# A change to a kernel

A Trainium2 kernel in raw Bass. Each change is traced through the code before it is run; then its result is given, and at the end why.

## The inputs

From the reference program:

~~~python
kernel_name = 'mk_adaln_ffn_d1_seqx_r8_489a11'
~~~

The reference program's inputs, by name, type and shape:

~~~text
x: float32 [8, 128, 256]
cond_2048: float32 [8, 256]
L0_cond_ada_w: float32 [256, 1536]
L0_cond_ada_b: float32 [1536]
L0_cond_qkv_w: float32 [256, 6144]
L0_cond_qkv_b: float32 [6144]
L0_cond_out_w: float32 [2048, 256]
L0_cond_out_b: float32 [256]
L0_cond_ffn_w1: float32 [256, 1024]
L0_cond_ffn_b1: float32 [1024]
L0_cond_ffn_w2: float32 [1024, 256]
L0_cond_ffn_b2: float32 [256]
L0_ffn_W_fc: float32 [1024, 256]
L0_ffn_W_proj: float32 [256, 1024]
~~~

## The kernel

This version passes the check below. Parts that the changes do not touch are left out, as marked.

~~~python
from contextlib import ExitStack
import concourse.bass as bass
from concourse import mybir
F32 = mybir.dt.float32
F32R = mybir.dt.float32r
BF16 = mybir.dt.bfloat16
ALU = mybir.AluOpType
ACT = mybir.ActivationFunctionType
AX = mybir.AxisListType
P = 128
B = 8
D = 256
KD = D // P
H = 16
HG = 4
NG = H // HG
SQ = 4
NQ = B // SQ
# ... lines 19 to 21 left out
UG = NQ * HG
NU = NG * UG
# ... lines 24 to 36 left out
BQ, BK, BV, BS, BO, BY = 0, 1, 2, 3, 4, 6
def adaln_block(nc, x, cond, ada_w, ada_b, qkv_w, qkv_b, out_w, out_b, ffn_w1, ffn_b1, ffn_w2, ffn_b2,
                w_fc, w_proj, out):
    ctx = ExitStack()
    with ctx:
        def sb(name, shape, dt=F32):
            return ctx.enter_context(nc.sbuf_tensor(name, shape, dt))
        def sem(name):
            return ctx.enter_context(nc.semaphore(name))
        xt = sb("xt", [P, B, D])
        xr = sb("xr", [P, B, D])
        yT = sb("yT", [P, KD, B * P])
        xfull = sb("xfull", [P, KD, TQ])
        x_hi = sb("x_hi", [P, KD, B * P], F32R)
        x_lo = sb("x_lo", [P, KD, B * P], F32R)
# ... lines 52 to 72 left out
        vals = nc.alloc_sbuf_tensor_at("vals", [P, B, HG * P], F32, offset=hid_at)
# ... lines 74 to 101 left out
        t_w = sb("t_w", [P, NG, 2 * PIECE], BF16)
        condT = sb("condT", [P, KD, B])
        bias = sb("bias", [P, NBIAS])
        ada = sb("ada", [P, NA, B])
        ident = sb("ident", [P, P])
        ident_bf = sb("ident_bf", [P, P], BF16)
        neg_half = sb("neg_half", [P, SQ])
        stats = sb("stats", [P, 2 * B, 6])
        mv = sb("mv", [P, 2 * B, 2])
        var_eps = sb("var_eps", [P, 2 * B])
        rstd = sb("rstd", [P, 2 * B])
        scratch = sb("scratch", [P, SQ])
        ones = sb("ones", [P, 2])
        root = sb("root", [P, B])
        rms_eps = sb("rms_eps", [P, 1])
        rms = sb("rms", [P, B])
        xn = prob[:, :, :, :].rearrange("p a s t -> p (a s t)").rearrange("p (s d) -> p s d", s=SQ)
        rows = t_up[:, :].bitcast(F32)
        crow, arow, brow = rows[0:B, 0:D], rows[0:NA, D:D + P], rows[0:NBIAS - NA, D + P:D + 2 * P]
        ada_w1 = hbuf[:, :, :]
        ada_w2 = t_w[:, :, :].rearrange("p g n -> p (g n)").bitcast(F32).rearrange("p (k n) -> p k n", k=KD)
        xT = xr[:, :, :].rearrange("p (k a) d -> p k (a d)", k=KD)
        raw_w1 = raw_qk[:, :, :].rearrange("p a b -> p (a b)")
        xn2 = raw_qk[:, 2:4, :].rearrange("p a b -> p (a b)").rearrange("p (s d) -> p s d", s=SQ)
# ... lines 126 to 137 left out
        w2T = wqk_lo[:, :, :].rearrange("p a b -> p (a b)")
        bank = [ctx.enter_context(nc.psum_tensor(f"bank{n}", [P, TQ], F32)) for n in range(8)]
        cond_in, arow_in, bias_in, ada1_in, ada2_in = (
            sem(n) for n in ("cond_in", "arow_in", "bias_in", "ada1_in", "ada2_in"))
        x0_in, x1_in = [sem("x0a_in"), sem("x0b_in")], sem("x1_in")
        st0_done, mv0_done, ve0_done, rstd0_done = (sem(n) for n in ("st0_done", "mv0_done", "ve0_done", "rstd0_done"))
        scale_bias = sem("scale_bias")
        wqk0_in = sem("wqk0_in")
        wqk_in, wv_in, wo_in, tern_in = sem("wqk_in"), sem("wv_in"), sem("wo_in"), sem("tern_in")
        w1_in, w2_in, out_done_dma = sem("w1_in"), sem("w2_in"), sem("out_stored")
        zeroed, ident_set, half_set = sem("zeroed"), sem("ident_set"), sem("half_set")
        small_t, small_cp = sem("small_t"), sem("small_cp")
        ada_mm, ada_ready = sem("ada_mm"), sem("ada_ready")
        st_done, mv_done, ve_done, rstd_done, xn_done, xt_done = (
# ... lines 152 to 158 stand in the diff
        w1_h, w1_l, w2_h, w2_l = (sem(n) for n in ("w1_h", "w1_l", "w2_h", "w2_l"))
        q_mm, k_mm, s_mm, t_mm, v_mm, pv_mm, out_mm = (
            sem(n) for n in ("q_mm", "k_mm", "s_mm", "t_mm", "v_mm", "pv_mm", "out_mm"))
        exp_done, p_done, v_done, o_h, o_l = (sem(n) for n in ("exp_done", "p_done", "v_done", "o_h", "o_l"))
        q0_done, k0_done, q1_done, k1_done = (sem(n) for n in ("q0_done", "k0_done", "q1_done", "k1_done"))
        p1_mm, p2_mm, p3_mm, p4_mm, p5_mm, p6_mm, p7_mm = (sem(f"p{n}_mm") for n in range(1, 8))
        p1_cp, u2_cp, u3_cp = sem("p1_cp"), sem("u2_cp"), sem("u3_cp")
        xc_raw, xc_h, xc_l = sem("xc_raw"), sem("xc_h"), sem("xc_l")
        ws_raw, ws_h, ws_l = sem("ws_raw"), sem("ws_h"), sem("ws_l")
        max_done, rinv_done, y_acc = (sem(n) for n in ("max_done", "rinv_done", "y_acc"))
        norm_done = sem("norm_done")
        t_cast, t_summed, t_scaled, t_thrd, t_cmp, t_q, t_done = (
            sem(n) for n in ("t_cast", "t_summed", "t_scaled", "t_thrd", "t_cmp", "t_q", "t_done"))
        gate_mul, gated, gt_mm, xraw_mm, xT_done = (
            sem(n) for n in ("gate_mul", "gated", "gt_mm", "xraw_mm", "xT_done"))
        f1_mm, gelu_done, h_h, h_l, f2_mm, f2_gated, x3_done = (
            sem(n) for n in ("f1_mm", "gelu_done", "h_h", "h_l", "f2_mm", "f2_gated", "x3_done"))
        wt_mm, w1T_done, w2T_done = sem("wt_mm"), sem("w1T_done"), sem("w2T_done")
        relu_done, scaled, last_done = sem("relu_done"), sem("scaled"), sem("last_done")
        z_mm, r_done, r_h, r_l, sq_done, sq_sum, sum_mm, y3_mm, fin = (
            sem(n) for n in ("z_mm", "r_done", "r_h", "r_l", "sq_done", "sq_sum", "sum_mm", "y3_mm", "fin"))
        ones_set, root_done, rms_done, eps_set = sem("ones_set"), sem("root_done"), sem("rms_done"), sem("eps_set")
        block = ctx.enter_context(nc.Block())
        qkv_v = qkv_w.rearrange("(k p) (s g n) -> g s p k n", p=P, s=3, g=NG)
        out_v = out_w.rearrange("(g a p) d -> g p a d", g=NG, a=HG)
        w2_v = ffn_w2.rearrange("(n c p) d -> n p c d", n=2, p=P)
        fc_v = w_fc.rearrange("(g n p) d -> g p n d", g=NG, p=P)
        proj_v = w_proj.rearrange("(m p) (g c) -> g p m c", p=P, g=NG)
        BE = BO + 1
        PAIR_AT = {4: 0, 0: 1, 1: 2, 2: 3}
        V_AT = {3: ((4, BQ), (5, BK), (6, BQ), (7, BE)), 5: ((0, BQ), (1, BK)), 6: ((2, BQ),), 7: ((3, BK),)}
        V_LAST = {3: ((4, BQ), (5, BK)), 4: ((6, BE),), 5: ((7, BE),)}
# ... lines 191 to 193 left out
        ON_SCALAR = (3, 5)
        BACK = ((BE, BK), (BE, BO))
        Y3 = (2, 3, 4, 5, 7, 2, 3, 6)
        V_FIRST = (BV, BO, BO + 1, BY)
        def v_count(G, b):
            return UG * G + (b + 1 if b >= SQ else UG + b + 1)
        def group_units(G, js):
            for j in js:
                yield (G, j) if j < UG else (G + 1, j - UG)
        def pair_head(G, j):
            return (G + 1, 0) if j == 4 else (G, PAIR_AT[j])
        def head(G, a):
            return HG * G + a
        def pair(G, a):
# ... lines 208 to 213 stand in the diff
            if quad == 1:
                return hid_hi[:, c, :], hid_lo[:, c, :]
            if c < 4:
                return tuple(t[:, c, :] for t in w1_chunks)
            return tuple(t[:, c % 2, :] for t in (wv_chunks if c < 6 else wo_chunks))
        @block.sync
        def _(sp):
            for h in range(2):
                s = slice(h * SQ // 2, (h + 1) * SQ // 2)
                sp.dma_start(xt[:, s, :], x[s].rearrange("b t d -> t b d")).then_inc(x0_in[h], 16)
            sp.dma_start(ada_w1, ada_w[:, 0:2 * D].rearrange("(k p) n -> p k n", p=P)).then_inc(ada1_in, 16)
            sp.wait_ge(x0_in[1], 16)
            for s in range(2):
                sp.dma_start(raw_qk[:, s * KD:(s + 1) * KD, 0:P], qkv_v[0, s][:, :, 0:P]).then_inc(wqk0_in, 16)
            sp.dma_start(raw_v[:, :, :], qkv_v[0, 2]).then_inc(wv_in, 16)
            for s in range(2):
                sp.dma_start(raw_qk[:, s * KD:(s + 1) * KD, P:HG * P], qkv_v[0, s][:, :, P:HG * P]).then_inc(wqk_in, 16)
            sp.dma_start(xt[:, SQ:B, :], x[SQ:B].rearrange("b t d -> t b d")).then_inc(x1_in, 16)
            sp.dma_start(ada_w2, ada_w[:, 2 * D:6 * D].rearrange("(k p) n -> p k n", p=P)).then_inc(ada2_in, 16)
            sp.dma_start(raw_o[:, :, :], out_v[0]).then_inc(wo_in, 16)
            sp.dma_start(raw_w2[:, :].rearrange("p (c d) -> p c d", c=NC // 2), w2_v[0]).then_inc(w2_in, 16)
            sp.dma_start(t_raw[:, 0, :].rearrange("p (n d) -> p n d", n=2), fc_v[0]).then_inc(tern_in, 16)
            sp.dma_start(t_raw[:, 1, :].rearrange("p (m c) -> p m c", m=2), proj_v[0]).then_inc(tern_in, 16)
            with sp.Fori(0, NG - 1) as G:
                sp.wait_ge(wv_l, KD * G + KD)
                sp.nop(nofuse=True)
                sp.dma_start(raw_v[:, :, :], qkv_v[bass.ds(G + 1, 1), 2].rearrange("a p k n -> p (a k) n")).then_inc(wv_in, 16)
                sp.wait_ge(wqk_l, HG * G + HG)
                sp.nop(nofuse=True)
                for s in range(2):
                    sp.dma_start(raw_qk[:, s * KD:(s + 1) * KD, :],
                                 qkv_v[bass.ds(G + 1, 1), s].rearrange("a p k n -> p (a k) n")).then_inc(wqk_in, 16)
                sp.wait_ge(wo_l, 2 * G + 2)
                sp.nop(nofuse=True)
# ... lines 248 to 254 stand in the diff
                             fc_v[bass.ds(G + 1, 1)].rearrange("g p n d -> p (g n) d")).then_inc(tern_in, 16)
# ... lines 256 to 262 stand in the diff
            sp.dma_start(raw_w2[:, :].rearrange("p (c d) -> p c d", c=NC // 2), w2_v[1]).then_inc(w2_in, 16)
            for b in (0, 1, 2, 3, 4, 5, 7):
                if b < B - 1:
                    sp.wait_ge(fin, b + 1)
                else:
                    sp.wait_ge(last_done, 1)
                sp.dma_start(out[b], xr[:, b, :]).then_inc(out_done_dma, 16)
            sp.wait_ge(out_done_dma, 16 * B)
        @block.gpsimd
        def _(pool):
            nc.gpsimd.memset(ident[:, :], 0.0).then_inc(zeroed, 1)
            nc.gpsimd.memset(neg_half[:, :], -0.5).then_inc(half_set, 1)
            pool.wait_ge(zeroed, 1)
            nc.gpsimd.affine_select(out=ident[:, :], in_=ident[:, :], compare_op=ALU.not_equal, fill=1.0,
                                    base=0, pattern=[[-1, P]], channel_multiplier=1).then_inc(ident_set, 1)
# ... lines 278 to 316 left out
            def ternary_values(G):
                pool.wait_ge(t_q, G + 1)
                dst = t_w[:, G, :] if isinstance(G, int) else t_w[:, bass.ds(G, 1), :].rearrange("p g n -> p (g n)")
# ... lines 320 to 333 left out
            def unit(G, j, last=False):
                if j == 4 and not last:
# ... lines 336 to 342 left out
                if j == 2:
                    if last:
# ... lines 345 to 347 left out
                if last:
# ... lines 349 to 358 left out
                    if j == 7:
                        pool.wait_ge(xn_done, 3)
# ... lines 361 to 381 left out
            pool.wait_ge(xn_done, 2)
# ... lines 383 to 388 left out
            with pool.Fori(0, NG - 1) as G:
# ... lines 390 to 395 left out
            for j in range(2, UG):
                unit(NG - 1, j, last=True)
            rstd_of(3)
            nc.gpsimd.memset(rms_eps[:, :], RMS_EPS).then_inc(eps_set, 1)
            pool.wait_ge(scaled, 1)
            nc.gpsimd.tensor_tensor(xr[:, B - 1, :], h2[:, 1, 0:D], xt[:, B - 1, :], ALU.add).then_inc(last_done, 1)
        @block.scalar
        def _(act):
            def hi_part(hi, raw, hi_sem):
                nc.scalar.activation(hi, raw, ACT.Copy).then_inc(hi_sem, 1)
            def wkeep_v(k, loaded):
                act.wait_ge(wv_in, loaded)
                hi_part(wv_hi[:, k, :], raw_v[:, k, :], wv_h)
            def wqk_hi_part(a, loaded, loads=wqk_in):
                act.wait_ge(loads, loaded)
                hi_part(wqk_hi[:, :, a * P:(a + 1) * P], raw_qk[:, :, a * P:(a + 1) * P], wqk_h)
            def wo_hi_part(n, loaded):
                act.wait_ge(wo_in, loaded)
# ... lines 414 to 425 stand in the diff
                hi_part(x_hi[:, 0, cols(quad)], xf[:, 0, :], xs_hi)
                act.wait_ge(mod_d, e + 1)
                hi_part(x_hi[:, 1, cols(quad)], xfull[:, 1, :], xs_hi)
# ... lines 429 to 435 stand in the diff
                    m.then_inc(full, 1)
                    act.wait_ge(full, 1)
                    hi_part(x_hi[:, k, SQ // 2 * P:SQ * P], xq0[:, k, SQ // 2 * P:SQ * P], hi)
            def biased_hi(hi, psum, at, ready, count, hi_sem):
                act.wait_ge(ready, count)
                act.nop(nofuse=True)
                nc.scalar.activation(hi, psum, ACT.Identity, bias=bias[:, bass.ds(at, 1)]).then_inc(hi_sem, 1)
            def keep_v(b, count, src=BV):
                act.wait_ge(v_mm, count)
                act.nop(nofuse=True)
                nc.scalar.activation(vals[:, b, :], bank[src][:, :], ACT.Copy).then_inc(v_done, 1)
            def scaled_k(dst, psum, a, ready, count, done):
                act.wait_ge(ready, count)
                act.nop(nofuse=True)
                nc.scalar.activation(dst, psum, ACT.Identity, bias=kbias[:, bass.ds(a, 1)], scale=SCALE).then_inc(done, 1)
            def keep_k0(a, count):
                scaled_k(kT[:, :], bank[BK][:, :], (HG * (NG - 1) if a == HG - 1 else 0) + a, k_mm, count, k0_done)
            def keep_q1(a, G, count):
                act.wait_ge(q_mm, count)
                nc.scalar.activation(q1T[:, a, :], bank[BQ][:, :], ACT.Identity,
                                     bias=bias[:, HG * G + QB + a:HG * G + QB + a + 1]).then_inc(q1_done, 1)
            def keep_k1(a, G, count):
                scaled_k(k1T[:, a, :], bank[BV][:, :], HG * G + a, k_mm, count, k1_done)
            def copy_p1(G, a):
                act.wait_ge(p1_mm, pair(G, a))
                act.nop(nofuse=True)
                nc.scalar.activation(p1, bank[BQ][:, :], ACT.Copy).then_inc(p1_cp, 1)
            def copy_u2(G, a):
                act.wait_ge(p6_mm, pair(G, a))
                act.nop(nofuse=True)
                nc.scalar.activation(u2, bank[BQ][:, :], ACT.Copy).then_inc(u2_cp, 1)
            def copy_u3(G, a):
                scaled_k(u3[:, :], bank[BQ][:, :], HG * G + a, p7_mm, pair(G, a), u3_cp)
            def pair_k0(G, a):
                scaled_k(kT[:, :], bank[BQ][:, :], HG * G + a, p4_mm, pair(G, a), k0_done)
# ... lines 471 to 475 left out
            def exps(i, j, seqs):
                for s in seqs:
                    e = nc.scalar.activation(prob[:, j % 2, s, :], bank[BS][:, s * P:(s + 1) * P], ACT.Exp,
                                             bias=negmax[:, j % 2, s:s + 1],
                                             accum_out=rowsum[:, j % 2, s:s + 1])
                if SQ - 1 in seqs:
                    e.then_inc(exp_done, 1)
            def o_hi_part(G, j):
                biased_hi(head_output(j)[0][:, :], bank[BO][:, :], HG * G + VB + j % HG, pv_mm, UG * G + j + 1, o_h)
            def before(G, j):
                return (G, j - 1) if j else (G - 1, UG - 1)
# ... lines 487 to 491 left out
                hi_part(w2_hi[:, n * TQ:(n + 1) * TQ], raw_w2[:, n % 2 * TQ:(n % 2 + 1) * TQ], w2_h)
            def cast_ternary(loaded):
                act.wait_ge(tern_in, loaded)
                nc.scalar.activation(t_bf[:, :], t_raw[:, :, :].rearrange("p a b -> p (a b)"), ACT.Copy).then_inc(t_cast, 1)
            def keep_p(i):
                act.wait_ge(t_mm, i + 1)
                nc.scalar.activation(probT[:, :, :].rearrange("p s t -> p (s t)"), bank[BV][:, :], ACT.Copy).then_inc(p_done, 1)
            def unit(G, j, last=False):
                i = UG * G + j
                pair_unit = j in PAIR_AT and not last
                if last and j >= UG - 2:
                    keep_p(i - 1)
                if j == 4 and not last:
                    for k in range(KD):
# ... lines 506 to 513 stand in the diff
                    keep_v(7, v_count(G, 7), BE)
                exps(i, j, range(2, SQ))
                if last and j == 2:
                    keep_k0(HG - 1, 7)
                    w2_hi_part(0)
                    w2_hi_part(1)
                if pair_unit:
                    copy_u3(*pair_head(G, j))
# ... lines 522 to 530 stand in the diff
                if not last:
                    if j in (5, 6, 7):
                        wqk_hi_part(WS_AT[j], 32 * G + 64)
                    if j in WS_AT:
                        ws_hi_part(G + 1, WS_AT[j])
                for b, src in vs[2:]:
                    keep_v(b, v_count(G, b), src)
                if pair_unit:
                    pair_k0(*pair_head(G, j))
                if j == 1:
                    wo_hi_part(0, 16 * G + 16)
                    cast_ternary(32 * G + 32)
                if j == 2:
                    wo_hi_part(1, 16 * G + 16)
                    if not last:
                        wqk_hi_part(0, 32 * G + 64)
                if last:
# ... lines 548 to 551 left out
            for src, at, n in ((qkv_b, QB, 3 * H), (out_b, OB, KD), (ffn_b1, F1B, NC), (ffn_b2, F2B, KD)):
                act.dma_start(brow[at - NA:at - NA + n, :], src.rearrange("(n p) -> n p", p=P)).then_inc(bias_in, 16)
            act.wait_ge(small_t, 1)
            nc.scalar.activation(condT[:, :, :], bank[7][:, 0:KD * B].rearrange("p (k b) -> p k b", k=KD), ACT.Copy).then_inc(small_cp, 1)
# ... lines 556 to 568 left out
            nc.scalar.activation(xT[:, 0, cols(0)], bank[BE][:, :], ACT.Copy).then_inc(xT_done, 1)
# ... lines 570 to 589 left out
            with act.Fori(0, NG - 1) as G:
                for g, j in group_units(G, range(2, UG + 2)):
                    unit(g, j)
            for j in range(2, UG):
                unit(NG - 1, j, last=True)
            modulate(2, SHIFT2, SCALE2, bank[0:2])
            keep_p(NU - 1)
            act.wait_ge(half_set, 1)
            nc.scalar.activation(scratch[:, :], neg_half[:, :], ACT.Gelu)
            def ffn1_gelu(quad, c):
# ... lines 600 to 605 left out
                if n == 0:
                    o_hi_part(NG - 1, UG - 1)
# ... lines 608 to 679 left out
            act.wait_ge(y3_mm, B)
            act.wait_ge(rms_done, 2)
            nc.scalar.activation(h2[:, 1, 0:D], bank[Y3[B - 1]][:, 0:D], ACT.Copy, scale=rms[:, B - 1:B]).then_inc(scaled, 1)
            act.wait_ge(fin, B - 1)
            act.dma_start(out[B - 2], xr[:, B - 2, :]).then_inc(out_done_dma, 16)
        @block.vector
        def _(dve):
            nc.vector.memset(yT[:, :, :], 0.0).then_inc(y_acc, 1)
            dve.wait_ge(ident_set, 1)
            nc.vector.tensor_copy(ident_bf[:, :], ident[:, :]).then_inc(ident_set, 1)
            def rows_of(e, s):
                if e < NQ:
                    return xt[:, e * SQ + s, :]
                return bank[BACK[e - NQ][s // 2]][:, s % 2 * D:(s % 2 + 1) * D]
# ... lines 694 to 698 left out
                for s in range(SQ):
                    m = nc.vector.bn_aggr(mv[:, e * SQ + s, :], stats[:, e * SQ + s, :])
                m.then_inc(mv_done, 1)
            def normalise(e):
                dve.wait_ge(mv_done, e)
                dve.wait_ge(rstd_done, e)
                if e == 1:
                    dve.wait_ge(xt0_done, 2 * KD)
                if e > 1:
                    dve.wait_ge(xt_done, e - 1)
                if e == NQ:
                    dve.wait_ge(w1_l, 4)
                xn_e = xn2 if e >= NQ else xn1
                for s in range(SQ):
# ... lines 713 to 718 stand in the diff
                dve.wait_ge(x0_in[h], 16)
                for s in range(s0, s0 + SQ // 2):
                    m = nc.vector.bn_stats(stats[:, s, :], xt[:, s, :])
                m.then_inc(st0_done, 1)
                dve.wait_ge(st0_done, h + 1)
                for s in range(s0, s0 + SQ // 2):
                    m = nc.vector.bn_aggr(mv[:, s, :], stats[:, s, :])
                m.then_inc(mv0_done, 1)
            def normalise_half(h):
                dve.wait_ge(mv0_done, h + 1)
                dve.wait_ge(rstd0_done, h + 1)
                for s in range(h * SQ // 2, (h + 1) * SQ // 2):
                    nc.vector.tensor_scalar(xn[:, s, :], xt[:, s, :], mv[:, s, 0:1], rstd[:, s:s + 1],
# ... lines 732 to 743 stand in the diff
                split_lo(quad, KD * e)
# ... lines 745 to 751 stand in the diff
                    m.then_inc(full, 1)
                    dve.wait_ge(full, 1)
                    nc.vector.tensor_copy(x_hi[:, k, 0:SQ // 2 * P], xq0[:, k, 0:SQ // 2 * P]).then_inc(hi, 1)
                dve.wait_ge(hi1_d, 1)
                dve.wait_ge(hi1_a, 1)
                x_lo_part(0, 1, xq0)
                dve.wait_ge(hi0_d, 1)
                dve.wait_ge(xs_hi, 1)
                x_lo_part(0, 0, xq0)
            def x_lo_part(quad, k, xf=xfull):
                nc.vector.tensor_tensor(x_lo[:, k, cols(quad)], xf[:, k, :], x_hi[:, k, cols(quad)].bitcast(F32),
                                        ALU.subtract).then_inc(xs_lo, 1)
            def split_lo(quad, count):
                for k in range(KD):
# ... lines 766 to 773 left out
            def biased(dst, src, at, done):
                nc.vector.tensor_scalar(dst, src, bias[:, at:at + 1], None, ALU.add).then_inc(done, 1)
            def keep_q0(a, G, count):
                dve.wait_ge(q_mm, count)
                biased(qT[:, :], bank[BQ][:, :], HG * G + QB + a, q0_done)
# ... lines 779 to 784 left out
            def joined(dst, src, at, part, done):
                nc.vector.scalar_tensor_tensor(out=dst, in0=src, scalar=bias[:, bass.ds(at, 1)], in1=part,
                                               op0=ALU.add, op1=ALU.add).then_inc(done, 1)
            def pair_q0(G, a):
                dve.wait_ge(p1_cp, pair(G, a))
                dve.wait_ge(p2_mm, pair(G, a))
                joined(qT[:, :], bank[BK][:, :], HG * G + QB + a, p1, q0_done)
            def pair_k1(G, a):
                dve.wait_ge(u3_cp, pair(G, a))
                dve.wait_ge(p5_mm, pair(G, a))
                nc.vector.scalar_tensor_tensor(out=k1T[:, a, :], in0=bank[BE][:, :], scalar=SCALE, in1=u3[:, :],
                                               op0=ALU.mult, op1=ALU.add).then_inc(k1_done, 1)
            def pair_q1(G, a):
                dve.wait_ge(p3_mm, pair(G, a))
                joined(q1T[:, a, :], bank[BE][:, :], HG * G + QB + a, u2, q1_done)
# ... lines 800 to 813 left out
            def o_lo_part(G, j):
                hi, lo = head_output(j)
                dve.wait_ge(o_h, UG * G + j + 1)
                nc.vector.scalar_tensor_tensor(out=lo[:, :], in0=bank[BO][:, :], scalar=bias[:, bass.ds(HG * G + VB + j % HG, 1)],
                                               in1=hi[:, :].bitcast(F32), op0=ALU.add, op1=ALU.subtract).then_inc(o_l, 1)
            def before(G, j, n):
                return (G, j - n) if j >= n else (G - 1, UG + j - n)
            def gate_y(quad):
                dve.wait_ge(y_acc, NQ * NG + quad)
# ... lines 823 to 825 left out
            def add_x(quad):
                if quad:
                    dve.wait_ge(xT1_in, 16 * KD * SQ)
# ... lines 829 to 831 left out
                for c in range(KD):
                    dve.wait_ge(gate_mul, KD * quad + c + 1)
                    nc.vector.tensor_tensor(yT[:, c, cols(quad)], yT[:, c, cols(quad)], xT[:, c, cols(quad)], ALU.add).then_inc(gated, 1)
            def accumulate(i, G, quad, last=False):
                dve.wait_ge(out_mm, i + 1)
                dve.wait_ge(y_acc, NQ * G + quad + 1)
                for c in range(KD):
                    y = yT[:, c, cols(quad)]
                    if last:
# ... lines 841 to 863 left out
            def unit(G, j, last=False):
                i = UG * G + j
                first, second = (isinstance(i, int) and i == n for n in range(2))
                pair_unit = j in PAIR_AT and not last and not first and not second
                end = last and j >= UG - 2
                if not first and not second:
                    o_lo_part(*before(G, j, 2))
                dve.wait_ge(s_mm, i + 1)
                nc.vector.tensor_reduce(negmax[:, j % 2, :], bank[BS][:, :].rearrange("p (s t) -> p s t", s=SQ),
# ... lines 873 to 875 left out
                if last and j == 3:
# ... lines 877 to 881 left out
                if last and j == UG - 1:
                    normalise(2)
                if last and j == UG - 2:
                    dve.wait_ge(gt_mm, 1)
                    stats_of(2)
                dve.wait_ge(exp_done, i + 1)
# ... lines 888 to 892 left out
                if last and j == 2:
                    keep_q0(HG - 1, NG - 1, 7)
                if j == 5:
                    accumulate(i - 2, G, 0, last)
                if last and j == 5:
# ... lines 898 to 901 left out
                if j == (2 if last else 3):
                    ternary_scale(G, free=last)
                if j == 3 and not last:
                    ternary_compare(G, 1)
                if last and j == 3:
                    dve.wait_ge(norm_done, i + 1)
                if j == (3 if last else 4):
# ... lines 909 to 918 left out
            def ada_part(n, c0, c1, src):
                dve.wait_ge(scale_bias, 1)
                dve.wait_ge(ada_mm, 1 + SQ * n)
                nc.vector.tensor_tensor(ada[:, c0:c1, :], src[:, c0 * B:c1 * B].rearrange("p (c b) -> p c b", b=B),
                                        bias[:, c0:c1].unsqueeze(2).broadcast_to([P, c1 - c0, B]), ALU.add).then_inc(ada_ready, 1)
# ... lines 924 to 926 left out
            nc.vector.tensor_copy(xT[:, 1, cols(0)], bank[BS][:, :]).then_inc(xT1_done, 1)
# ... lines 928 to 937 left out
            keep_qk1(0, 0, 3, BQ, BK)
            x_sums()
            keep_qk1(1, 0, 4, BE, BY)
# ... lines 941 to 944 left out
            keep_qk1(2, 0, 6, BE, BY)
            with dve.Fori(0, NG - 1) as G:
                for g, j in group_units(G, range(2, UG + 2)):
                    unit(g, j)
            for j in range(2, UG):
                unit(NG - 1, j, last=True)
            o_lo_part(NG - 1, UG - 2)
# ... lines 952 to 977 left out
            for c in range(NC):
                if c == 0:
                    o_lo_part(NG - 1, UG - 1)
                h_lo_part(0, c)
                if c == 1:
                    accumulate(NU - 1, NG - 1, 1, last=True)
# ... lines 984 to 1077 left out
        def _(pe):
# ... lines 1079 to 1087 left out
            def qk_products(a, G, quad, banks=(BQ, BK), last=False):
                pe.wait_ge(wqk_l, HG * G + a + 1)
                project(bank[banks[0]], 0, a, quad).then_inc(q_mm, 1)
                if last:
# ... lines 1092 to 1101 left out
            def pair_p1(G, a):
                pe.wait_ge(wqk_l, head(G, a) + 1)
                product(BQ, "raw", 0, a, "raw", (0, 0), start=True).then_inc(p1_mm, 1)
            def pair_p2(G, a):
                product(BK, "raw", 1, a, "raw", (1, 0), start=True).then_inc(p2_mm, 1)
            def pair_p6(G, a):
# ... lines 1108 to 1110 left out
                product(BQ, "sum", 1, a, "sum", 1).then_inc(p6_mm, 1)
            def pair_p5_begun(G, a):
# ... lines 1113 to 1115 left out
                nc.tensor.matmul(bank[BE][:, :], ws_hi[:, 0, s], xc_hi[:, 0, :], start=True, stop=False, skip_group_check=True)
            def pair_p5_ended(G, a):
                s = slice(a * P, (a + 1) * P)
                nc.tensor.matmul(bank[BE][:, :], ws_hi[:, 0, s], xc_lo[:, 0, :], start=False, stop=False, skip_group_check=True)
                nc.tensor.matmul(bank[BE][:, :], ws_lo[:, 0, s], xc_hi[:, 0, :], start=False, stop=True,
                                 skip_group_check=True).then_inc(p5_mm, 1)
            def pair_p7(G, a):
                pe.wait_ge(u2_cp, pair(G, a))
                product(BQ, "sum", 2, a, "sum", 2).then_inc(p7_mm, 1)
            def pair_p4(G, a):
                pe.wait_ge(u3_cp, pair(G, a))
                product(BQ, "raw", 3, a, "sum", 3).then_inc(p4_mm, 1)
            def pair_p3(G, a):
                pe.wait_ge(k1_done, head(G, a) + 1)
                product(BE, "sum", 3, a, "raw", (1, 1)).then_inc(p3_mm, 1)
# ... lines 1131 to 1134 left out
            def scores(G, j):
# ... lines 1136 to 1139 left out
                if not (isinstance(G, int) and UG * G + j == 0):
                    pe.wait_ge(exp_done, UG * G + j)
                for s in range(SQ):
                    t = slice(s * P, (s + 1) * P)
                    m = nc.tensor.matmul(bank[BS][:, t], q[:, t], k[:, t], start=True, stop=True)
                m.then_inc(s_mm, 1)
            def transpose_p(i, j):
                pe.wait_ge(norm_done, i + 1)
                for s in range(SQ):
                    m = nc.tensor.transpose(bank[BV][:, s * P:(s + 1) * P], prob[:, j % 2, s, :], ident[:, :])
                m.then_inc(t_mm, 1)
            def pv(G, j):
                a, quad = j % HG, j // HG
                pe.wait_ge(p_done, UG * G + j + 1)
                if isinstance(G, int) and UG * G + j == NU - 2:
                    pe.wait_ge(o_l, NU - 2)
                pe.wait_ge(v_done, UG * G + SQ * (quad + 1))
                for s in range(SQ):
# ... lines 1158 to 1164 stand in the diff
                    pe.wait_ge(wo_l, 2 * G + 1 + a // 2)
                    if a == 0:
                        pe.wait_ge(y_acc, NQ * G + quad + 1)
# ... lines 1168 to 1177 stand in the diff
                    out_half(G, j, c)
            def before(G, j, n):
                return (G, j - n) if j >= n else (G - 1, UG + j - n)
            def pair_unit(G, j):
                i, (g, a) = UG * G + j, pair_head(G, j)
                scores(G, j)
                if j == 4:
                    pe.wait_ge(v_done, v_count(G, 6))
                if j == 0:
                    pe.wait_ge(v_done, v_count(G - 1, 2))
                pair_p1(g, a)
                transpose_p(i - 1, (j - 1) % 2)
                if j == 0:
                    pe.wait_ge(v_done, v_count(G - 1, 3))
                pair_p2(g, a)
                pair_p6(g, a)
                pv(*before(G, j, 1))
                if j == 4:
                    pe.wait_ge(v_done, v_count(G, 7))
                pair_p5_begun(g, a)
# ... lines 1198 to 1206 stand in the diff
                scores(G, j)
                transpose_p(i - 1, (j - 1) % 2)
                if j == 3:
                    pe.wait_ge(q1_done, head(G, 3) + 1)
                if j == 5:
                    pe.wait_ge(q0_done, head(G + 1, 0) + 1)
                    pe.wait_ge(k0_done, head(G + 1, 0) + 1)
                if j > 5:
                    pe.wait_ge(v_done, v_count(G, j - 6))
                first, *others = V_AT[j]
                v_block(VG, *first)
                if others:
                    v_block(VG, *others.pop(0))
                out_product(*before(G, j, 2))
                pv(*before(G, j, 1))
# ... lines 1222 to 1230 left out
            def last_unit(j, extra=None):
                G, i = NG - 1, UG * (NG - 1) + j
# ... lines 1233 to 1236 left out
                if j == 3:
                    v_block(G, 4, BQ)
                    v_block(G, 5, BK)
                if j == 4:
                    pe.wait_ge(q1_done, head(G, 2) + 1)
                    v_block(G, 6, BE)
                if j == 5:
                    pe.wait_ge(v_done, v_count(G, 6))
                    v_block(G, 7, BE)
                if j == UG - 2:
                    pe.wait_ge(v_done, v_count(G, 5))
                    qk_products(HG - 1, G, 1, (BQ, BV), last=True)
                    extra()
                if j == UG - 2:
                    pe.wait_ge(o_l, UG * G + j - 1)
                    pv(*before(G, j, 1))
                out_product(*before(G, j, 2))
# ... lines 1254 to 1262 stand in the diff
                        pe.wait_ge(x1_in, 16)
                    else:
                        pe.wait_ge(x0_in[s // 2], 16)
                    m = nc.tensor.transpose(dst[:, s * P:(s + 1) * P], xt[:, quad * SQ + s, k * P:(k + 1) * P], ident[:, :])
                return m
            def transpose_raw(quad, dst):
                for k in range(KD):
                    m = transpose_raw_half(quad, k, dst[k])
                m.then_inc(xraw_mm, 1)
            def keep_awake(n):
                for _ in range(n):
                    nc.tensor.matmul(bank[BQ][:, 0:P], ident[:, :], ident[:, :], start=True, stop=True)
            pe.wait_ge(ident_set, 1)
            keep_awake(5)
            pe.wait_ge(cond_in, 16)
            for k in range(KD):
                m = nc.tensor.transpose(bank[7][:, k * B:(k + 1) * B], crow[:, k * P:(k + 1) * P], ident[0:B, 0:B])
            m.then_inc(small_t, 1)
            pe.wait_ge(arow_in, 16)
            nc.tensor.transpose(bank[6][:, 0:NA], arow, ident[0:NA, 0:NA]).then_inc(small_t, 1)
            def ada_product(c0, c1, w, dst):
                at = 0 if w is ada_w1 else GATE1
                for c in range(c0, c1):
                    for k in range(KD):
                        m = nc.tensor.matmul(dst[:, c * B:(c + 1) * B], w[:, k, (c - at) * P:(c - at + 1) * P],
                                             condT[:, k, :], start=k == 0, stop=k == KD - 1)
                m.then_inc(ada_mm, 1)
            def transpose_x(e, dst):
                src = xn2 if e >= NQ else xn1
                pe.wait_ge(xn_done, e + 1)
                for k in range(KD):
                    for s in range(SQ):
                        m = nc.tensor.transpose(dst[k][:, s * P:(s + 1) * P], src[:, s, k * P:(k + 1) * P], ident[:, :])
                m.then_inc(xt_done, 1)
            def transpose_first(seqs, k):
                dst = bank[6:8] if seqs[0] else (bank[BV], bank[BO])
                for s in seqs:
                    if s < SQ - 1:
                        pe.wait_ge(xn0_done, s + 1)
                    else:
# ... lines 1303 to 1315 stand in the diff
            def first_qk():
                dsts = (bank[BQ], bank[BK])
                pe.wait_ge(wqk_h, 1)
                for k in (1, 0):
                    if k:
                        pe.wait_ge(hi1_d, 1)
                        pe.wait_ge(hi1_a, 1)
                    else:
                        pe.wait_ge(hi0_d, 1)
                        pe.wait_ge(xs_hi, 1)
                    for w in (wqk_hi, wqk_lo):
                        if w is wqk_lo:
                            pe.wait_ge(wqk_l, 1)
                        for n in range(2):
# ... lines 1330 to 1332 left out
                nc.tensor.transpose(bank[4][:, 0:NBIAS - NA], brow, ident[0:NBIAS - NA, 0:NBIAS - NA]).then_inc(small_t, 1)
# ... lines 1334 to 1339 left out
            def first_values():
                for k in range(KD):
                    pe.wait_ge(wv_h, k + 1)
                    for part in (x_hi, x_lo):
                        nc.tensor.matmul(bank[BV][:, :], part[:, k, 0:P], wv_hi[:, k, :], start=k == 0 and part is x_hi, stop=False)
# ... lines 1345 to 1373 left out
            qk_products(1, 0, 1, (BE, BY))
# ... lines 1375 to 1381 left out
            qk_products(2, 0, 1, (BE, BY))
            pe.wait_ge(ada_ready, 2)
            with pe.Fori(0, NG - 1) as G:
                for g, j in group_units(G, range(2, UG + 2)):
                    unit(g, j)
            def transpose_y(quad):
                for c in range(KD):
                    pe.wait_ge(gated, KD * quad + c + 1)
                    for s in range(SQ):
                        m = nc.tensor.transpose(bank[BACK[quad][s // 2]][:, (s % 2) * D + c * P:(s % 2) * D + (c + 1) * P],
                                                yT[:, c, cols(quad, s)], ident[:, :])
                m.then_inc(gt_mm, 1)
            def transpose_y0():
                pe.wait_ge(v_done, UG * NG)
# ... lines 1396 to 1398 left out
            out_product(NG - 1, UG - 2)
# ... lines 1400 to 1432 left out
            def first_ffn1():
                for k in range(KD):
                    pe.wait_ge(xs_hi, 2 * KD + k)
                    for part in (w1_hi, w1_lo):
                        nc.tensor.matmul(bank[0][:, :], part[:, k * HID:k * HID + P], x_hi[:, k, cols(0)],
                                         start=k == 0 and part is w1_hi, stop=False)
# ... lines 1439 to 1444 left out
            for c in range(NC):
                if c:
                    ffn1(0, c)
                else:
                    first_ffn1()
                    pv(NG - 1, UG - 1)
                if c == 2:
                    out_product(NG - 1, UG - 1)
                if c == 6:
                    transpose_y(1)
                    pe.wait_ge(t_done, NG)
# ... lines 1456 to 1459 left out
            pe.wait_ge(y_acc, NQ * NG + 1)
# ... lines 1461 to 1472 left out
            def ternary1(quad, c):
# ... lines 1474 to 1476 left out
                for k in range(KD):
                    w = w1T[:, k * HID + c * P:k * HID + (c + 1) * P]
                    for part in (x_hi, x_lo):
                        m = nc.tensor.matmul(bank[n % 2][:, :], w, part[:, k, cols(quad)],
                                             start=k == 0 and part is x_hi, stop=k == KD - 1 and part is x_lo)
                m.then_inc(z_mm, 1)
            def ternary2(quad, c, seqs):
                pe.wait_ge(r_l, NC * quad + c + 1)
                for s in seqs:
                    if quad and c == 0 and s in (1, 2):
                        pe.wait_ge(fin, s)
                    for n, part in enumerate(hidden(quad, c)):
                        m = nc.tensor.matmul(bank[Y3[quad * SQ + s]][:, 0:D], part[:, s * P:(s + 1) * P], w2T[:, c * D:(c + 1) * D],
# ... lines 1490 to 1555 left out
~~~

## The check

Each version is built for the chip and then run in the instruction-level simulator with its race detector on. The run must end, and the outputs must be finite and agree with the reference within bounds. A version can fail by a data race, a semaphore race, a deadlock, NaN or inf, wrong values, a read of memory that it has not written, or a refusal by the build. The simulator fills memory that was never written with NaN and refuses most reads of bytes that still belong to an earlier tile.

## Change 1, to the kernel above

~~~diff
--- before.py
+++ after.py
@@ -152,7 +152,7 @@
             sem(n) for n in ("st_done", "mv_done", "ve_done", "rstd_done", "xn_done", "xt_done"))
         mod_a, mod_d, xs_hi, xs_lo = sem("mod_a"), sem("mod_d"), sem("xs_hi"), sem("xs_lo")
         xn0_done, xt0_done, m1_d, m1_a = sem("xn0_done"), sem("xt0_done"), sem("m1_d"), sem("m1_a")
-        xT1_in = sem("xT1_in")
+        xT1_in, xn2_done, xt2_half = sem("xT1_in"), sem("xn2_done"), sem("xt2_half")
         hi1_d, hi1_a, hi0_d, xT1_done = sem("hi1_d"), sem("hi1_a"), sem("hi0_d"), sem("xT1_done")
         wqk_h, wqk_l, wv_h, wv_l, wo_h, wo_l = (
             sem(n) for n in ("wqk_h", "wqk_l", "wv_h", "wv_l", "wo_h", "wo_l"))
@@ -208,6 +208,9 @@
             return HG * G + a - 2
         def cols(quad, s=None):
             return slice(quad * TQ, (quad + 1) * TQ) if s is None else slice((quad * SQ + s) * P, (quad * SQ + s + 1) * P)
+        def third_x(k, s):
+            at = s % 2 * P
+            return bank[((BQ, BS), (BK, BE))[s // 2][k]][:, at:at + P]
         def head_output(j):
             return (o2_hi, o2_lo) if j % 2 else (o_hi, o_lo)
         def hidden(quad, c):
@@ -248,7 +251,8 @@
                 sp.dma_start(raw_o[:, :, :], out_v[bass.ds(G + 1, 1)].rearrange("g p a d -> p (g a) d")).then_inc(wo_in, 16)
                 for k in range(KD):
                     sp.dma_start(xT[:, k, bass.ds((G + SQ) * P, P)],
-                                 x[bass.ds(G + SQ, 1), :, k * P:(k + 1) * P].rearrange("b t p -> p (b t)"), allow_slow_non_contiguous=True).then_inc(xT1_in, 16)
+                                 x[bass.ds(G + SQ, 1), :, k * P:(k + 1) * P].rearrange("b t p -> p (b t)"),
+                                 allow_slow_non_contiguous=True).then_inc(xT1_in, 16)
                 sp.wait_ge(t_cast, G + 1)
                 sp.nop(nofuse=True)
                 sp.dma_start(t_raw[:, 0, :].rearrange("p (n d) -> p n d", n=2),
@@ -256,7 +260,8 @@
                 sp.dma_start(t_raw[:, 1, :].rearrange("p (m c) -> p m c", m=2),
                              proj_v[bass.ds(G + 1, 1)].rearrange("g p m c -> p (g m) c")).then_inc(tern_in, 16)
             for k in range(KD):
-                sp.dma_start(xT[:, k, (B - 1) * P:B * P], x[B - 1, :, k * P:(k + 1) * P].rearrange("t p -> p t"), allow_slow_non_contiguous=True).then_inc(xT1_in, 16)
+                sp.dma_start(xT[:, k, (B - 1) * P:B * P], x[B - 1, :, k * P:(k + 1) * P].rearrange("t p -> p t"),
+                             allow_slow_non_contiguous=True).then_inc(xT1_in, 16)
             sp.wait_ge(wqk_l, HG * NG)
             sp.dma_start(raw_w1.rearrange("p (k n) -> p k n", k=KD), ffn_w1.rearrange("(k p) n -> p k n", p=P)).then_inc(w1_in, 16)
             sp.wait_ge(w2_l, 2)
@@ -414,12 +419,18 @@
                 hi_part(wo_hi[:, 2 * n:2 * n + 2, :], raw_o[:, 2 * n:2 * n + 2, :], wo_h)
             def modulate(e, shift, scale, src):
                 quad, xf = e % NQ, xfull
-                act.wait_ge(xt_done, e)
+                if e == NQ:
+                    act.wait_ge(xt2_half, 1)
+                else:
+                    act.wait_ge(xt_done, e)
                 act.wait_ge(ada_ready, 1 if e < NQ else 2)
                 act.wait_ge(xs_lo, KD * e)
                 for s in range(SQ):
                     b = quad * SQ + s
-                    m = nc.scalar.activation(xf[:, 0, s * P:(s + 1) * P], src[0][:, s * P:(s + 1) * P], ACT.Identity,
+                    if e == NQ and s == SQ // 2:
+                        act.wait_ge(xt_done, e)
+                    part = third_x(0, s) if e == NQ else src[0][:, s * P:(s + 1) * P]
+                    m = nc.scalar.activation(xf[:, 0, s * P:(s + 1) * P], part, ACT.Identity,
                                              bias=ada[:, shift, b:b + 1], scale=ada[:, scale, b:b + 1])
                 m.then_inc(mod_a, 1)
                 act.wait_ge(mod_a, e + 1)
@@ -429,7 +440,7 @@
             def modulate_first():
                 act.wait_ge(ada_ready, 1)
                 for k, src, full, hi in ((1, bank[7], m1_a, hi1_a), (0, bank[6], mod_a, xs_hi)):
-                    act.wait_ge(xt0_done, 2 * KD - k)
+                    act.wait_ge(xt0_done, 4 - 2 * k)
                     for b in range(SQ // 2, SQ):
                         m = nc.scalar.activation(xq0[:, k, b * P:(b + 1) * P], src[:, b * P:(b + 1) * P], ACT.Identity,
                                                  bias=ada[:, SHIFT1 + k, b:b + 1], scale=ada[:, SCALE1 + k, b:b + 1])
@@ -506,8 +517,12 @@
                         wkeep_v(k, 16 * G + 32)
                 if pair_unit:
                     copy_p1(*pair_head(G, j))
+                if last and j == 6:
+                    keep_q1(HG - 1, NG - 1, 8)
                 act.wait_ge(max_done, i + 1)
                 exps(i, j, range(2))
+                if last and j == 6:
+                    keep_k1(HG - 1, NG - 1, 8)
                 if pair_unit:
                     copy_u2(*pair_head(G, j))
                 if last and j == 5:
@@ -522,9 +537,6 @@
                 vs = (V_LAST if last else V_AT).get(j, ())
                 for b, src in vs[:0 if last and j == 5 else 2]:
                     keep_v(b, v_count(G, b), src)
-                if last and j == 6:
-                    keep_q1(HG - 1, NG - 1, 8)
-                    keep_k1(HG - 1, NG - 1, 8)
                 o_hi_part(*before(G, j))
                 if last and j == 6:
                     w2_hi_part(2)
@@ -713,6 +725,8 @@
                     n = e * SQ + s
                     m = nc.vector.tensor_scalar(xn_e[:, s, :], rows_of(e, s), mv[:, n, 0:1], rstd[:, n:n + 1],
                                                 ALU.subtract, ALU.mult)
+                    if e == NQ and s < SQ - 1:
+                        m.then_inc(xn2_done, 1)
                 m.then_inc(xn_done, 1)
             def stats_half(h):
                 s0 = h * SQ // 2
@@ -732,12 +746,18 @@
                                             ALU.subtract, ALU.mult).then_inc(xn0_done if s < SQ - 1 else xn_done, 1)
             def modulate(e, shift, scale, src):
                 quad, xf = e % NQ, xfull
-                dve.wait_ge(xt_done, e)
+                if e == NQ:
+                    dve.wait_ge(xt2_half, 1)
+                else:
+                    dve.wait_ge(xt_done, e)
                 dve.wait_ge(ada_ready, 1 if e < NQ else 2)
                 dve.wait_ge(xs_lo, KD * e)
                 for s in range(SQ):
                     b = quad * SQ + s
-                    m = nc.vector.tensor_scalar(xf[:, 1, s * P:(s + 1) * P], src[1][:, s * P:(s + 1) * P],
+                    if e == NQ and s == SQ // 2:
+                        dve.wait_ge(xt_done, e)
+                    part = third_x(1, s) if e == NQ else src[1][:, s * P:(s + 1) * P]
+                    m = nc.vector.tensor_scalar(xf[:, 1, s * P:(s + 1) * P], part,
                                                 ada[:, scale + 1, b:b + 1], ada[:, shift + 1, b:b + 1], ALU.mult, ALU.add)
                 m.then_inc(mod_d, 1)
                 dve.wait_ge(mod_d, e + 1)
@@ -745,7 +765,7 @@
             def modulate_first():
                 dve.wait_ge(ada_ready, 1)
                 for k, src, full, hi in ((1, bank[BO], m1_d, hi1_d), (0, bank[BV], mod_d, hi0_d)):
-                    dve.wait_ge(xt0_done, KD - k)
+                    dve.wait_ge(xt0_done, 3 - 2 * k)
                     for b in range(SQ // 2):
                         m = nc.vector.tensor_scalar(xq0[:, k, b * P:(b + 1) * P], src[:, b * P:(b + 1) * P],
                                                     ada[:, SCALE1 + k, b:b + 1], ada[:, SHIFT1 + k, b:b + 1], ALU.mult, ALU.add)
@@ -1158,7 +1178,7 @@
                     b, h = quad * SQ + s, slice(a * P, (a + 1) * P)
                     m = nc.tensor.matmul(bank[BO][:, s * P:(s + 1) * P], vals[:, b, h], probT[:, s, :], start=True, stop=True)
                 m.then_inc(pv_mm, 1)
-            def out_half(G, j, c, parts=(0, 1, 2)):
+            def out_half(G, j, c):
                 a, quad = j % HG, j // HG
                 if c == 0:
                     pe.wait_ge(o_l, UG * G + j + 1)
@@ -1168,10 +1188,10 @@
                 hi, lo = head_output(j)
                 w = slice(c * P, (c + 1) * P)
                 pairs = (wo_hi[:, a, w], hi), (wo_hi[:, a, w], lo), (wo_lo[:, a, w], hi)
-                for n in parts:
+                for n in range(3):
                     m = nc.tensor.matmul(bank[BY + c][:, :], pairs[n][0], pairs[n][1][:, :], start=a == 0 and n == 0,
                                          stop=a == HG - 1 and n == 2, skip_group_check=True)
-                if c == KD - 1 and 2 in parts:
+                if c == KD - 1:
                     m.then_inc(out_mm, 1)
             def out_product(G, j):
                 for c in range(KD):
@@ -1198,9 +1218,8 @@
                 pair_p7(g, a)
                 pair_p5_ended(g, a)
                 out_half(*before(G, j, 2), 0)
-                out_half(*before(G, j, 2), 1, (0,))
                 pair_p4(g, a)
-                out_half(*before(G, j, 2), 1, (1, 2))
+                out_half(*before(G, j, 2), 1)
                 pair_p3(g, a)
             def value_unit(G, j):
                 i, VG = UG * G + j, G if j == 3 else G + 1
@@ -1254,9 +1273,20 @@
                 if j != UG - 2:
                     pv(*before(G, j, 1))
                 if j == UG - 1:
-                    transpose_x(2, bank[0:2])
-                    pe.wait_ge(exp_done, NU)
+                    transpose_third()
                     transpose_p(i, j % 2)
+            def transpose_third():
+                for s in range(SQ):
+                    if s == 0:
+                        pe.wait_ge(exp_done, NU)
+                    if s < SQ - 1:
+                        pe.wait_ge(xn2_done, s + 1)
+                    else:
+                        pe.wait_ge(xn_done, 3)
+                    for k in range(KD):
+                        m = nc.tensor.transpose(third_x(k, s), xn2[:, s, k * P:(k + 1) * P], ident[:, :])
+                    if s % 2:
+                        m.then_inc(xt_done if s == SQ - 1 else xt2_half, 1)
             def transpose_raw_half(quad, k, dst):
                 for s in range(SQ):
                     if quad:
@@ -1303,13 +1333,13 @@
                         pe.wait_ge(xn_done, 1)
                     m = nc.tensor.transpose(dst[k][:, s * P:(s + 1) * P], xn[:, s, k * P:(k + 1) * P], ident[:, :])
                 m.then_inc(xt0_done, 1)
-            keep_awake(5)
-            transpose_first((0, 1), 1)
-            transpose_first((0, 1), 0)
+            keep_awake(7)
             pe.wait_ge(small_cp, 2)
             pe.wait_ge(ada1_in, 16)
             ada_product(0, GATE1, ada_w1, bank[5])
+            transpose_first((0, 1), 1)
             transpose_first((2, 3), 1)
+            transpose_first((0, 1), 0)
             transpose_first((2, 3), 0)
             pe.wait_ge(ada_ready, 1)
             transpose_raw(0, (bank[BE], bank[BS]))
~~~

### Trace

1. The hunks, in order.
- Semaphores `xn2_done` and `xt2_half` are added.
- `third_x(k, s)` is added. It maps s=0,1 to banks BQ=0 (k=0) and BS=3 (k=1), and s=2,3 to BK=1 and BE=5, at columns 0:128 or 128:256.
- Two `xT1_in` DMA lines are rewrapped.
- ACT `modulate` for e=2 waits on `xt2_half`, then on `xt_done`, and reads `third_x(0, s)`.
- ACT `modulate_first` has new `xt0_done` counts.
- ACT `keep_q1` and `keep_k1` move earlier in last unit j=6.
- DVE `normalise(2)` increments `xn2_done` for s=0..2.
- DVE `modulate` and `modulate_first` change as ACT's do.
- `out_half` loses `parts`.
- The pair unit issues `pair_p4` before all of `out_half(..., 1)`.
- `transpose_third` replaces `transpose_x(2, bank[0:2])`.
- In the start-up, `keep_awake` goes from 5 to 7, `ada_product` moves ahead, and the order becomes (0,1)k1, (2,3)k1, (0,1)k0, (2,3)k0.

2. The rewraps change no operand. The two new semaphores each have one incrementing engine: DVE for `xn2_done`, PE for `xt2_half`. Closed.

3. Start-up counts. Each `transpose_first` gives `xt0_done` one increment, so k=1 half 0 is 1, k=1 half 1 is 2, k=0 half 0 is 3 and k=0 half 1 is 4. DVE waits `3 - 2 * k`, which is 1 for k=1 and 3 for k=0. ACT waits `4 - 2 * k`, which is 2 and 4. All four match. `normalise(1)` waits `xt0_done` 4, the full total. Closed by the counts.

4. Does moving `ada_product` first make a cycle? It waits `small_cp` 2 and `ada1_in` 16. ACT copies condT after `small_t` 1, which PE gives before this point. `modulate_first` waits `ada_ready` first, so it follows `ada_product`. Banks 6 and 7 are still protected from the (2,3) transposes by the `small_cp` wait, which stays in front. Bank 5 takes `ada_product` and is reused by `transpose_raw` only after `pe.wait_ge(ada_ready, 1)`. The producer of the second `small_cp` is left out, but nothing printed makes it wait on `xt0_done`. No cycle appears.

5. `out_half`: with n in 0,1,2 the three matmuls still run in order in bank BY+c, with start only at a=0, n=0. `out_mm` still comes from c=1 after n=2. `pair_p4` writes BQ, a different bank from BY+1, so interleaving does not matter. Closed.

6. Could the early `keep_q1` in last unit 6 block ACT for ever? It waits `q_mm` 8. PE's `last_unit(6)` needs `v_done` at `v_count(G, 5)`, and `V_LAST[3]` keeps sequences 4 and 5 on ACT in unit 3. `keep_p(i - 1)` on ACT stands before `keep_q1`, so bank BV can be freed for the k product, which `keep_k1` then reads after `exps(i, j, range(2))`. `max_done` for unit 30 needs `s_mm` 31; the place of `scores` in `last_unit` is left out, as is the body of `qk_products` between its products. On the printed lines nothing PE needs here comes from ACT's later exps. No deadlock is shown.

7. `transpose_third`, waits. s=0 waits `exp_done` 32 and `xn2_done` 1; s=1 waits 2; s=2 waits 3; s=3 waits `xn_done` 3. `xt2_half` becomes 1 after s=1 and `xt_done` becomes 2 after s=3. ACT and DVE wait `xt2_half` 1, then at s=2 `xt_done` 2. The counts agree. DVE's unit 31 runs its max before `normalise(2)`, so ACT's exps of unit 31 can give `exp_done` 32 without PE's transposes. No cycle.

8. First-half banks. Bank 3 held the scores of unit 31, whose last reader is exps, covered by `exp_done` 32. Bank 0 was read by `keep_q1` in unit 30, earlier on ACT's FIFO than that exp. `transpose_y` put the rows into BACK[0] = (5, 1), so banks 0 and 3 hold none of them. While ACT and DVE read banks 0 and 3 for s=0,1, PE writes banks 1 and 5. Closed.

9. Second-half banks. `rows_of(2, s)` returns `bank[BACK[0][s // 2]]`: bank 5 for s=0,1, and bank 1 for s=2,3, at columns 0:256 and 256:512. PE's s=2 transposes go to bank 1 columns 0:128 (k=0) and bank 5 columns 0:128 (k=1). Bank 5 was last read by s=1, and `xn2_done` 3 implies that is over. Is bank 1 also finished?

10. `xn2_done` reaches 3 when DVE's s=2 `tensor_scalar` completes. The next DVE instruction, s=3, reads `bank[1][:, 256:512]`, and its completion is `xn_done` 3. PE's s=2 wait is only `pe.wait_ge(xn2_done, s + 1)` = 3. Thus `nc.tensor.transpose(third_x(0, 2), ...)` writes bank 1 with no edge to the s=3 read of bank 1, on all four quadrants. The columns 0:128 and 256:512 are disjoint, so no value is overwritten. The Trainium skill's PSUM page says that TensorE writing and VectorE reading one bank and quadrant together collide even on disjoint columns, and must be guarded by bank, not address. The deleted `transpose_x(2, ...)` had waited `xn_done` 3 before any write.

11. Does another wait order the pair? `exp_done` 32 comes from ACT, which waits on DVE's max, issued before `normalise(2)`; nothing there follows s=3. `xn_done` 3 is waited on PE only at s=3, after the s=2 transposes have been issued. The pair is unordered. DVE begins s=3 right behind s=2, the very moment PE is released, so an overlap is likely whenever exp of unit 31 is already done.

12. Later readers: `first_ffn1` waits `xs_hi` before bank 0. Bank 5 is rewritten by `transpose_y(1)` at c=6, after the x_hi of both halves. These hold.

13. Weighing: the start-up order, the moved keeps and the semaphore counts hold on the printed lines. The one fault is bank 1, where PE's s=2 transpose and DVE's s=3 normalise are unordered. The bytes are disjoint, so values would stay right if bank conflicts went unchecked; the forecast is a reported PSUM bank conflict.

Verdict before the run: it fails with a data race (chance of passing: 22 in 100).

### Result

The version failed with a data race.

~~~text
PsumBankConflict: PSUM bank conflict (core 0): PE WRITE(bank1) and the earlier DVE READ(bank1) both use PSUM bank 1, partitions 0-31, and nothing orders them: the earlier instruction is DVE instruction #269 and engine PE is only synchronized with DVE instructions through #268.
Prior Instruction I-1550 : DVE TensorScalarPtr out=[dt.float32@raw_qk_set+1792:[[2048, 128], [1, 256]]] in=[dt.float32@bank1_set+256:[[512, 128], [1, 256]], dt.float32@mv_set+22:[[32, 128], [1, 1]], dt.float32@rstd_set+11:[[16, 128], [1, 1]]] op0=AluOpType.subtract reverse0=False op1=AluOpType.mult reverse1=False apply_transpose=False is_tensor_scalar_addr=False is_scalar_tensor_tensor=False is_tensor_tensor_scan=False negate_second_output=False  update:S[xn_done]++1
Current Instruction I-2783 :  PE Matmult wait:S[xn2_done]>=3 out=[dt.float32@bank1_set:[[512, 128], [1, 128]]] in=[dt.float32@ident_set:[[128, 128], [1, 128]], dt.float32@raw_qk_set+1536:[[2048, 128], [1, 128]]] start_tensor_calc=True stop_tensor_calc=True is_transpose=True tile_size=(128, 128) tile_position=(0, 0) 
~~~

## Trying a fix

Step 10 found it: I-1550 is the s=3 normalise reading bank 1, and I-2783 the s=2, k=0 transpose released by `xn2_done` 3. The repair must put `xn_done` 3 before that write, while s=0 and s=1 keep their early start.

~~~diff
--- before.py
+++ after.py
@@ -1280,5 +1280,5 @@
                     if s == 0:
                         pe.wait_ge(exp_done, NU)
-                    if s < SQ - 1:
+                    if s < SQ // 2:
                         pe.wait_ge(xn2_done, s + 1)
                     else:
~~~

At s=2 PE now waits `xn_done` 3, which the last DVE read of bank 1 gives, and bank 5 was read before it. DVE needs no transpose of this group for that increment, so no cycle appears. The third `xn2_done` increment is merely uncounted and follows the counted ones on DVE. The first half still uses banks 0 and 3. The main risk is a fault in left-out lines around the start-up order or the moved keeps. Chance of passing: 88 in 100.

The patched version passed the check.

The run confirms that waiting for `xn_done` 3 before the s=2 transposes cures the fault; it was not run on a chip. The bank 3 and bank 0 transposes of s=0 and s=1 keep their early start. Given up is the overlap of the s=2 transposes with the s=3 normalise. For the k=0 transpose, which writes bank 1, that overlap is the conflict; the k=1 transpose writes bank 5 and waits only because it follows in PE's order. The third `xn2_done` increment now serves no wait, and the s=3 wait repeats the one at s=2.

## Why change 1 failed

The deciding rule, in the message and on the Trainium skill's PSUM page, goes by bank and partitions, so disjoint columns do not help. Before the change, the `xn_done` wait of `transpose_x(2, bank[0:2])` stood before every write.

A chip would be harmed where the two accesses overlap: that page measures such a pair as `PSUM_COLLISION`, with mostly wrong data for the reader. This version on a chip: not run.

The trace in hindsight. The forecast was right, and step 10 decided it, with step 11 showing that no other wait orders the pair.

Steps 4 and 6 rested partly on left-out lines: the producer of the second `small_cp`, the place of `scores` in `last_unit`, and the body of `qk_products`. The patch leaves the start-up order and the moved keeps as change 1 made them, and the patched version passed, so those doubts brought no fault in the check.

To carry over. When one wait on a producer's last step is split into per-step waits, check for each early PSUM write whether a later step of that producer, on another engine, still reads or writes the same bank in the same 32-partition quadrant, even at other columns.
